# A change to a kernel

A Trainium2 kernel in raw Bass. Each change is traced through the code before it is run; then its result is given, and at the end why.

## The inputs

From the reference program:

~~~python
kernel_name = 'mk_audio_tower_d2_tok_aud1d256_r4_42f6e2'
~~~

The reference program's inputs, by name, type and shape:

~~~text
x: float32 [16, 4096]
L0_attn_Q: float32 [8, 32, 64]
L0_attn_K: float32 [8, 32, 64]
L0_attn_VO: float32 [8, 64, 64]
L0_ffn_gate_w: float32 [64, 16]
L0_ffn_gate_b: float32 [16]
L0_ffn_w1: float32 [16, 64, 128]
L0_ffn_b1: float32 [16, 128]
L0_ffn_w2: float32 [16, 128, 64]
L0_ffn_b2: float32 [16, 64]
L0_ffn_gamma: float32 [64]
L0_ffn_beta: float32 [64]
L1_attn_Wqk: float32 [128, 64]
L1_attn_Wv: float32 [64, 64]
L1_attn_Wpos: float32 [8, 3]
L1_attn_bpos: float32 [8]
L1_attn_Wproj: float32 [64, 64]
L1_attn_bproj: float32 [64]
L1_attn_gating: float32 [8]
L1_ffn_router_w: float32 [8, 64]
L1_ffn_w1: float32 [8, 64, 64]
L1_ffn_b1: float32 [8, 64]
L1_ffn_w2: float32 [8, 64, 64]
L1_ffn_b2: float32 [8, 64]
~~~

## The kernel

This version passes the check below. Parts that the changes do not touch are left out, as marked.

~~~python
from contextlib import ExitStack
import numpy as np
import concourse.bass as bass
from concourse import mybir
ALU = mybir.AluOpType
ACT = mybir.ActivationFunctionType
AX = mybir.AxisListType
F32 = mybir.dt.float32
F32R = mybir.dt.float32r
BF16 = mybir.dt.bfloat16
U32 = mybir.dt.uint32
P = 128
B, SIG = 16, 4096
UP = 4
WIN = 64
NW = 255
HOP = WIN // UP
# ... lines 18 to 20 left out
D = WIN
WALL = 16 * P + 4 * P
Q0, K0, V0 = 0, 256, 512
GATE, ROUTER = slice(1024, 1040), slice(1040, 1048)
QK1, V1 = slice(1048, 1176), slice(1176, 1240)
W64 = 1240
NT = 2 * B
H = 8
PAIRS = H // 2
UNITS = B * PAIRS
CH = 8
TC = NT // CH
EPS = 1e-5
# ... lines 34 to 40 left out
def bc(ap, shape):
    return ap.broadcast_to(shape)
def span(start, n):
    return slice(start, start + n) if isinstance(start, int) else bass.ds(start, n)
class Chain:
    def __init__(self, eng, sem):
        self.eng, self.sem, self.n, self.base = eng, sem, 0, 0
    def __call__(self, ins):
        self.n += 1
        ins.then_inc(self.sem, 1)
        self.eng.wait_ge(self.sem, self.base + self.n)
    def loop(self, body, first, end, per):
        start = self.n
        with self.eng.Fori(first, end) as j:
            self.base = j * per - first * per
            body(j)
            assert self.n - start == per, (self.n - start, per)
            self.base = 0
        self.n = start + per * (end - first)
def tower(nc, x, taps, consts, w_raw, gate_b0, w1_01, b1_0, w2_0, b2_0, gamma,
          split_sel, wpos, wproj, bproj, b1_1, w2_1, b2_1, out):
    with ExitStack() as ctx:
        def sb(name, shape, dt=F32):
            return ctx.enter_context(nc.sbuf_tensor(name, shape, dt))
        ps = ctx.enter_context(nc.psum_tensor("ps", [P, 8, 512], F32))
        res = sb("res", [P, NT, D])
# ... lines 67 to 70 left out
        cst = sb("cst", [P, consts.shape[1]])
        ident_b = sb("ident_b", [P, P], BF16)
        small = sb("small", [P, 4 + H])
        rowsc = sb("rowsc", [P, 3, NT])
        w64 = sb("w64", [P, 3, W64], BF16)
        selqk = sb("selqk", [P, H, 3, P], BF16)
        pexp = sb("pexp", [P, 2, H, 256])
        pmax = sb("pmax", [P, 2, H])
        psum = sb("psum", [P, 2, H])
        wps = sb("wps", [P, P])
        bprojb = sb("bprojb", [P, D])
        gb = sb("gb", [P, 2, D])
        posw = sb("posw", [P, 5, H])
        gbs = sb("gbs", [P, 16])
        b1s = [sb("b1s0", [P, 16]), sb("b1s1", [P, 4])]
        w2s = [sb("w2s0", [P, 16, D]), sb("w2s1", [P, 4, D])]
        wall = sb("wall", [P, 3, WALL], BF16)
        wst = [wall[:, :, 0:16 * P], wall[:, :, 16 * P:WALL]]
        b2p = [sb("b2p0", [P, 3, D], BF16), sb("b2p1", [P, 3, D], BF16)]
# ... lines 90 to 96 stand in the diff
        o_iota = o_dft + P
        o_dist = o_iota + 16
        o_sel0 = o_dist + 2 * 256
        o_sel1 = o_sel0 + 16 * P
        o_neg = o_sel1 + 4 * 2 * 64
        ident = cst[:, o_id:o_id + P]
        dft = cst[:, o_dft:o_dft + P]
        iota = cst[:, o_iota:o_iota + 16]
        dist = cst[:, o_dist:o_dist + 512].rearrange("p (t k) -> p t k", t=2)
        held = []
        def sem(name):
            held.append(nc.alloc_semaphore(name))
            return held[-1]
        def phase(program, *args):
            program(*args)
            nc.clear_and_free_semaphores(held)
            held.clear()
            nc.all_engine_barrier()
        def chain(eng, name):
            return Chain(eng, sem(name))
        def tokens():
# ... lines 118 to 126 left out
            low = spec(4)
            raw, raw_rest = mid[:, 3328:3328 + W64], big[:, 13408:13408 + W64]
            s_raw, s_pw_in, s_z2 = sem("tok_raw_weights_in"), sem("tok_pos_weights_in"), sem("tok_interp1_rest")
# ... lines 130 to 133 left out
            s_sig, s_tw, s_cst, s_w, s_wz = sem("tok_signal_in"), sem("tok_taps_in"), sem("tok_consts_in"), sem("weights_in"), sem("w_zeroed")
            s_z, s_sq, s_kw = [sem("tok_interp0"), sem("tok_interp1")], sem("tok_window_parts"), sem("tok_kernelled")
            s_tr, s_kT, s_ft, s_pw = sem("tok_turned"), sem("tok_turned_out"), sem("tok_ft"), sem("tok_power")
            s_m2, s_mag, s_arg, s_mask = sem("tok_power_sum"), sem("tok_mag"), sem("tok_arg"), sem("tok_mask")
            s_abs, s_log, s_sm = sem("tok_abs"), sem("tok_log"), sem("tok_small")
            with nc.Block() as block:
                def squares(act, g):
                    nc.scalar.activation(power[:, g // 2, 8 * (g % 2):8 * (g % 2) + 8],
                                         ps[:, 2 + g % 2].rearrange("p (b k) -> p b k", b=8), ACT.Square).then_inc(s_pw, 1)
                def interpolate(eng, ch, t, first_b, n):
                    ch.eng.wait_ge(s_tw, 16)
                    bs = slice(first_b, first_b + n)
                    shape = [P, n, HOP, UP]
# ... lines 147 to 273 left out
                def _(pe):
                    pe.wait_ge(s_cst, 16)
                    for g in range(5):
                        if g < 4:
# ... lines 278 to 280 left out
                            for c in range(4):
                                pair = z[:, g // 2, 8 * (g % 2) + 2 * c:8 * (g % 2) + 2 * c + 2].rearrange("p b j -> p (b j)")
# ... lines 283 to 291 left out
        class ColumnParts:
# ... lines 293 to 302 left out
            def high(self, act, c):
                act.wait_ge(self.s_tr, c + 1)
                nc.scalar.activation(self.xa[:, c], ps[:, c % 2], ACT.Copy).then_inc(self.s_hi, 1)
                if not self.copy_on_dve:
                    nc.scalar.activation(self.xb[0:D, c], ps[0:D, c % 2], ACT.Copy).then_inc(self.s_h2, 1)
            def middle(self, act, c):
                act.wait_ge(self.s_r, c + 1)
                nc.scalar.activation(self.xa[D:P, c], column_rest[c % 2][D:P], ACT.Copy).then_inc(self.s_md, 1)
            def rest(self, dve, c):
# ... lines 312 to 319 left out
            def low(self, pool, c):
                pool.wait_ge(self.s_md, c + 1)
                nc.gpsimd.tensor_tensor(self.xb[D:P, c], column_rest[c % 2][D:P], self.xa[D:P, c], ALU.subtract).then_inc(self.s_lo, 1)
        def attention_prep0():
            sq = mid[:, 0:2048].rearrange("p (t d) -> p t d", t=NT)
            xc = mid[:, 2048:4096].rearrange("p (t d) -> p t d", t=NT)
            s_xc, s_sq, s_var, s_sd, s_x2 = (sem(f"a0_{n}") for n in ("centred", "squared", "var", "sd", "normed"))
            s_w, s_b2 = sem("a0_weights_in"), sem("a0_output_biases_in")
            cols = ColumnParts("a0", *columns, copy_on_dve=True)
            half = NT // 2
            halves = [slice(0, half), slice(half, NT)]
            mean, var, sd = rowsc[:, 0], rowsc[:, 1], rowsc[:, 2]
            with nc.Block() as block:
                @block.vector
                def _(dve):
                    link = chain(dve, "a0_dve")
                    for s in halves:
                        link(nc.vector.tensor_reduce(mean[:, s], res[:, s], AX.X, ALU.add))
                        link(nc.vector.tensor_scalar(mean[:, s], mean[:, s], -1.0 / D, None, ALU.mult))
                        nc.vector.tensor_tensor(xc[:, s], res[:, s], bc(mean[:, s].unsqueeze(2), [P, half, D]), ALU.add).then_inc(s_xc, 1)
                    for n, s in enumerate(halves):
                        dve.wait_ge(s_sq, n + 1)
                        link(nc.vector.tensor_reduce(var[:, s], sq[:, s], AX.X, ALU.add))
                        nc.vector.tensor_scalar(var[:, s], var[:, s], 1.0 / D, EPS, ALU.mult, ALU.add).then_inc(s_var, 1)
                    for n, s in enumerate(halves):
# ... lines 345 to 347 left out
                        for c in range(CH // 2 * n, CH // 2 * (n + 1), 2):
                            q = slice(TC * c, TC * c + 2 * TC)
                            shape = [P, 2 * TC, 2, D]
                            nc.vector.tensor_tensor(x2[:, q], bc(xc[:, q].unsqueeze(2), shape), bc(sd[:, q].unsqueeze(2).unsqueeze(3), shape), ALU.mult).then_inc(s_x2, 1)
# ... lines 352 to 357 left out
                def _(act):
# ... lines 359 to 361 left out
                    for n, s in enumerate(halves):
                        act.wait_ge(s_var, n + 1)
                        nc.scalar.activation(sd[:, s], var[:, s], ACT.Sqrt).then_inc(s_sd, 1)
                    for c in range(CH + 1):
                        if c < CH:
                            cols.high(act, c)
                        if c >= 1:
                            cols.middle(act, c - 1)
                @block.tensor
                def _(pe):
                    for c in range(CH):
                        pe.wait_ge(s_x2, c // 2 + 1)
                        cols.turn(pe, c)
                @block.gpsimd
                def _(pool):
                    link = chain(pool, "a0_pool")
                    link(nc.gpsimd.memset(b2p[0][:], 0.0))
                    link(nc.gpsimd.memset(b2p[1][:], 0.0))
                    for L, E3 in ((0, 48), (1, 24)):
                        pool.wait_ge(s_b2, 32)
                        raw_b, rest_b = (mid[0:E3, 4096 + 128 * L + D * n:4096 + 128 * L + D * n + D] for n in range(2))
                        hi, md, lo = (b2p[L][0:E3, n] for n in range(3))
                        link(nc.gpsimd.tensor_copy(hi, raw_b))
# ... lines 385 to 390 stand in the diff
                def _(sp):
                    for L, (E3, src) in enumerate(((48, b2_0), (24, b2_1))):
                        sp.dma_start(mid[0:E3, 4096 + 128 * L:4096 + 128 * L + D], src).then_inc(s_b2, 16)
                    sp.wait_ge(s_b2, 32)
                    n = 0
                    for dst, src in ((w2s[0][:], w2_0), (w2s[1][:], w2_1), (bprojb[:], bproj), (gb[:], gamma_beta)):
                        sp.dma_start(dst, src).then_inc(s_w, 16)
                        n += 16
                    sp.wait_ge(s_w, n)
        class TileNorm:
            def __init__(self, tag, link, work, n):
                self.link, self.n = link, n
                self.xc = work[:, 0:n * D].rearrange("p (t d) -> p t d", t=n)
                self.sq = work[:, n * D:2 * n * D].rearrange("p (t d) -> p t d", t=n)
                st = work[:, 2 * n * D:2 * n * D + 4 * n].rearrange("p (s t) -> p s t", s=4)
                self.sum, self.var, self.rs, self.nh = (st[:, s] for s in range(4))
                self.s_var, self.s_rs, self.s_nh = sem(tag + "_norm_var"), sem(tag + "_norm_rsd"), sem(tag + "_minus_half")
            def start(self):
                nc.vector.memset(self.nh, -0.5).then_inc(self.s_nh, 1)
            def mean(self, tiles):
                self.link(nc.vector.tensor_reduce(self.sum, tiles, AX.X, ALU.add))
                self.link(nc.vector.tensor_scalar(self.sum, self.sum, -1.0 / D, None, ALU.mult))
            def centre(self, tiles):
                self.link(nc.vector.tensor_tensor(self.xc, tiles, bc(self.sum.unsqueeze(2), [P, self.n, D]), ALU.add))
            def square(self):
                self.link(nc.vector.tensor_tensor(self.sq, self.xc, self.xc, ALU.mult))
            def variance(self):
                self.link(nc.vector.tensor_reduce(self.var, self.sq, AX.X, ALU.add))
                nc.vector.tensor_scalar(self.var, self.var, 1.0 / D, EPS, ALU.mult, ALU.add).then_inc(self.s_var, 1)
            def root(self, pool, i):
                pool.wait_ge(self.s_var, i + 1)
                nc.gpsimd.tensor_tensor(self.rs, self.var, self.nh, ALU.pow).then_inc(self.s_rs, 1)
            def scale_twice(self, dve, i, out_):
                dve.wait_ge(self.s_rs, i + 1)
                shape = [P, self.n, 2, D]
                self.link(nc.vector.tensor_tensor(out_, bc(self.xc.unsqueeze(2), shape), bc(self.rs.unsqueeze(2).unsqueeze(3), shape), ALU.mult))
# ... lines 427 to 430 left out
        def attention0():
            scale = D ** -0.5
            pos = [0]
            def take(n):
                a = big[:, pos[0]:pos[0] + n]
                pos[0] += n
                assert pos[0] <= 11264
                return a
# ... lines 439 to 445 left out
            new = take(2 * D).rearrange("p (t d) -> p t d", t=2)
            norm_work = take(512)
            work = take(64)
            quad = lambda n: work[:, 4 * n:4 * n + 4].rearrange("p (j t) -> p j t", j=2)
            mx, minus, total, inverse = quad(0), [quad(1), quad(2)], [quad(3), quad(4)], [quad(5), quad(6)]
            raw = mid[:, 0:WALL]
            rest = mid[:, WALL:2 * WALL]
# ... lines 453 to 464 left out
            norm = TileNorm("L0", link, norm_work, 2)
            part = lambda k: slice(512 * k, 512 * k + 512)
# ... lines 467 to 472 left out
            with nc.Block() as block:
                @block.tensor
                def _(pe):
# ... lines 476 to 524 left out
                    def slot(j, k, do=("unit", "turn", "pv")):
# ... lines 526 to 535 left out
                        if "turn" in do and (not known or U >= 1):
# ... lines 537 to 539 left out
                            turning = p == 2 and (not known or b >= 1)
# ... lines 541 to 564 left out
                def _(act):
                    def project_out(n, b, par):
# ... lines 567 to 571 left out
                        dst = (q32, k32)[n][par].rearrange("p g q -> p (g q)") if n < 2 else val[par][:, n - 2]
                        nc.scalar.activation(dst, M, ACT.Copy).then_inc(s_out, 1)
                    def slot(j, k, do=("unit",)):
# ... lines 575 to 585 left out
                        if "unit" in do:
# ... lines 587 to 589 left out
                            for jj in range(2):
                                for tq in range(2):
                                    last = nc.scalar.activation(e_sb[k % 2][:, jj, tq, 0:NW], S[k % 2][:, jj, tq, 0:NW], ACT.Exp, scale=scale,
                                                                bias=minus[k % 2][:, jj, tq:tq + 1], accum_out=total[k % 2][:, jj, tq:tq + 1])
# ... lines 594 to 681 left out
                def _(pool):
                    def fetch(b, par):
                        if not isinstance(b, int) or b >= 2:
                            pool.wait_ge(s_pr, 4 * (b - 1))
                        nc.gpsimd.tensor_copy(xs[par], xab[:, :, b]).then_inc(s_xs, 1)
# ... lines 687 to 709 left out
                def _(sp):
                    sp.dma_start(raw, w1_01).then_inc(s_raw, 16)
                    sp.wait_ge(s_raw, 16)
# ... lines 713 to 718 left out
        xa = big[:, 0:2048].bitcast(BF16).rearrange("p (c q) -> p c q", c=CH)
        xb = big[:, 2048:4096].bitcast(BF16).rearrange("p (c q) -> p c q", c=CH)
        ct = big[:, 4096:6144].bitcast(BF16).rearrange("p (c q) -> p c q", c=CH)
# ... lines 722 to 734 left out
            s_lg, s_lc = sem(t + "logits"), sem(t + "logits_out")
            s_dv, s_ex, s_c3, s_ctp, s_ct, s_zero = (sem(t + n) for n in ("gap", "gap_exp", "parts", "weights_turned", "weights_ready", "weights_zeroed"))
# ... lines 737 to 766 left out
                    def gap(n):
                        act.wait_ge(s_dv, n + 1)
                        s = slice(half * n, half * n + half)
                        nc.scalar.activation(wts[:, 0, s], wts[:, 0, s], ACT.Exp).then_inc(s_ex, 1)
                    def weights(c):
                        act.wait_ge(s_ctp, c + 1)
                        act.wait_ge(s_zero, 1)
                        nc.scalar.activation(ct[0:E3, c], ps[0:E3, 6 + c % 2, 0:256].bitcast(BF16), ACT.Copy).then_inc(s_ct, 1)
# ... lines 775 to 833 left out
                def _(pool):
                    link = chain(pool, t + "pool")
                    nc.gpsimd.memset(ct, 0.0).then_inc(s_zero, 1)
                    pool.wait_ge(s_zero, 1)
                    for c in range(CH):
                        cols.low(pool, c)
                    pool.wait_ge(cols.s_lo, CH)
                    link(nc.gpsimd.memset(selb[:], 0.0))
                    link(nc.gpsimd.tensor_copy(selb[0:E3, 0:n_sel].rearrange("p e f -> p (e f)"), cst[0:E3, o_sel:o_sel + n_sel * P]))
        def experts(L):
# ... lines 844 to 857 left out
            s_h, s_hid, s_cb, s_wgt, s_w2, s_y = (sem(t + n) for n in ("hidden", "activated", "weights_spread", "weighted", "second_done", "summed"))
            s_ysb, s_yt, s_fin, s_var, s_rs, s_out, s_nh = (sem(t + n) for n in ("sum_in_sbuf", "sum_turned", "added", "var", "rsd", "stored", "half"))
# ... lines 860 to 864 left out
            with nc.Block() as block:
# ... lines 866 to 915 left out
                    def y_out(c):
                        act.wait_ge(s_w2, NS * (c + 1))
                        if not isinstance(c, int) or c >= 1:
                            act.wait_ge(s_yt, c)
                        nc.scalar.activation(y_sb, Y, ACT.Copy).then_inc(s_ysb, 1)
# ... lines 921 to 937 left out
                    def next_norm(c):
                        return [lambda: norm.mean(new), lambda: norm.centre(new), norm.square, norm.variance, lambda: None,
                                lambda: norm.scale_twice(dve, c, x2[:, span(TC * c, TC)])]
# ... lines 941 to 944 left out
                        def total():
                            dve.wait_ge(s_yt, c + 1)
                            link(nc.vector.tensor_tensor(yy, y, x2[:, tl, 0], ALU.add))
                        def mean():
                            link(nc.vector.tensor_reduce(st[:, 0], yy, AX.X, ALU.add))
                            link(nc.vector.tensor_scalar(st[:, 0], st[:, 0], -1.0 / D, None, ALU.mult))
                        def centre():
                            link(nc.vector.tensor_tensor(yy, yy, bc(st[:, 0].unsqueeze(2), shape), ALU.add))
                        def square():
                            link(nc.vector.tensor_tensor(yq, yy, yy, ALU.mult))
                        def variance():
                            link(nc.vector.tensor_reduce(st[:, 1], yq, AX.X, ALU.add))
                            nc.vector.tensor_scalar(st[:, 2], st[:, 1], 1.0 / D, EPS, ALU.mult, ALU.add).then_inc(s_var, 1)
                        def scale():
                            dve.wait_ge(s_rs, c + 1)
                            link(nc.vector.tensor_tensor(yy, yy, bc(st[:, 3].unsqueeze(2), shape), ALU.mult))
                        def gain():
                            link(nc.vector.tensor_tensor(yy, yy, bc(gb[:, 0].unsqueeze(1), shape), ALU.mult))
                        def shift():
                            link(nc.vector.tensor_tensor(yy, yy, bc(gb[:, 1].unsqueeze(1), shape), ALU.add))
                        def add():
                            if L == 0:
                                link(nc.vector.tensor_tensor(new, res[:, tl], yy, ALU.add))
                            nc.vector.tensor_tensor(res[:, tl], res[:, tl], yy, ALU.add).then_inc(s_fin, 1)
                            dve.wait_ge(s_fin, c + 1)
# ... lines 970 to 1004 left out
                        def rsd(c):
                            pool.wait_ge(s_var, c + 1)
                            nc.gpsimd.tensor_tensor(st[:, 3], st[:, 2], nh, ALU.pow).then_inc(s_rs, 1)
# ... lines 1008 to 1017 left out
                    def _(sp):
                        sp.dma_start(raw_sel, split_sel).then_inc(s_sel, 16)
                        sp.wait_ge(s_sel, 16)
                else:
                    @block.sync
                    def _(sp):
                        def store(c):
                            sp.wait_ge(s_fin, c + 1)
                            for tq in range(2):
                                n = P - tq
                                src = res[0:n].rearrange("p (b t) d -> p b t d", t=2)
# ... lines 1029 to 1033 left out
        def attention1():
            scale = (D // H) ** -0.5
            pos = [0]
            def take(n, dt=F32):
                a = big[:, pos[0]:pos[0] + n]
                pos[0] += n
                assert pos[0] <= 8192
                return a if dt == F32 else a.bitcast(dt)
# ... lines 1042 to 1049 left out
            rest = take(256)
# ... lines 1051 to 1058 left out
            new = take(128).rearrange("p (t d) -> p t d", t=2)
# ... lines 1060 to 1066 left out
            Y = ps[:, 7, 288:288 + P].rearrange("p (t d) -> p t d", t=2)
# ... lines 1068 to 1070 left out
            s_OT, s_otr, s_bl, s_oTp, s_oT, s_y, s_fin = (sem("L1_" + n) for n in (
                "outputs_turned", "turned_outputs_read", "blended", "blend_turned", "blend_in_sbuf", "projected", "added"))
            s_zero = sem("L1_max_zeroed")
            link = chain(nc.vector, "L1_dve")
            norm = TileNorm("L1", link, take(512), 2)
# ... lines 1076 to 1079 left out
            with nc.Block() as block:
# ... lines 1081 to 1222 left out
                def _(dve):
                    link.eng = dve
                    def split(b, par):
                        dve.wait_ge(s_qkp, b + 1)
                        if not isinstance(b, int) or b >= 2:
                            dve.wait_ge(s_st, PAIRS * (b - 1))
                        hi, md, lo = (parts[par][:, n] for n in range(3))
                        link(nc.vector.tensor_copy(hi, QK))
                        link(nc.vector.tensor_tensor(rest, QK, hi, ALU.subtract))
                        link(nc.vector.tensor_copy(md, rest))
                        nc.vector.tensor_tensor(lo, rest, md, ALU.subtract).then_inc(s_parts, 1)
# ... lines 1234 to 1242 left out
                    def slot(j, k, do=("unit",)):
# ... lines 1244 to 1253 left out
                        if p == 2 and (not known or 1 <= b <= B):
# ... lines 1255 to 1259 left out
                            shape = [P, 2, H, D // H]
# ... lines 1261 to 1263 left out
                            nc.vector.tensor_tensor(by_head(blend), by_head(OT[:, :, 0:D]), bc(rgate.unsqueeze(3), shape), ALU.mult).then_inc(s_otr, 1)
# ... lines 1265 to 1268 left out
                            nc.vector.tensor_tensor(by_head(blend), by_head(blend), bc(asum.unsqueeze(3), shape), ALU.mult).then_inc(s_bl, 1)
                        if p == 0 and (not known or b >= 2):
                            dve.wait_ge(s_y, b - 1)
# ... lines 1272 to 1274 left out
                            nc.vector.tensor_tensor(rs, rs, hsum, ALU.add).then_inc(s_fin, 1)
                            dve.wait_ge(s_fin, b - 1)
# ... lines 1277 to 1285 left out
                    for n in range(2):
                        nc.vector.memset(mhl[n], 0.0).then_inc(s_zero, 1)
                    dve.wait_ge(s_zero, 2)
# ... lines 1289 to 1298 left out
                def _(pool):
                    def fetch(b, par):
                        if not isinstance(b, int) or b >= 2:
                            pool.wait_ge(s_qkp, b - 1)
                        nc.gpsimd.tensor_copy(xs[par], xab[:, :, b]).then_inc(s_xs, 1)
                    def pad(b, par):
                        if not isinstance(b, int) or b >= 2:
                            pool.wait_ge(s_PV, PAIRS * (b - 1))
                        for c in range(2):
                            last = nc.gpsimd.tensor_copy(v1own[par][:, c, :, 0:D // H],
                                                         vall[:, c, :, b])
                        last.then_inc(s_v, 1)
                    def turn(b, par):
                        fetch(b + 2, par)
                        pad(b, par)
                        if not isinstance(b, int) or b >= 3:
                            norm.root(pool, b - 3)
                    for b in range(2):
                        fetch(b, b)
                        pad(b, b)
                    for b in range(2, 4):
                        fetch(b, b - 2)
                    pool.wait_ge(norm.s_nh, 1)
                    turn(2, 0)
                    turn(3, 1)
                    with pool.Fori(2, B // 2 - 1) as j:
                        turn(2 * j, 0)
                        turn(2 * j + 1, 1)
                    turn(B - 2, 0)
# ... lines 1328 to 1333 stand in the diff
            st = big[:, 4608:4608 + 64]
            pinv = st[:, 0:16].rearrange("p (t h) -> p t h", t=2)
            gt = st[:, 16:24]
            s_v, s_vo, s_g, s_pt, s_ptc = (sem("a1_" + n) for n in ("values", "values_out", "gate_exp", "pos_turned", "pos_turned_out"))
            s_pv, s_pvs, s_pvt, s_pvo, s_pad = (sem("a1_" + n) for n in ("pos_values", "pos_values_in_sbuf", "pos_values_turned", "pos_values_out", "padded"))
            cols = ColumnParts("a1", *columns, copy_on_dve=True)
            with nc.Block() as block:
                @block.tensor
                def _(pe):
                    def pos_turn(h):
                        if h >= 2:
                            pe.wait_ge(s_ptc, h - 1)
                        for n in range(2):
                            for tq in range(2):
                                last = nc.tensor.transpose(ps[:, 4 + h % 2, 256 * n + P * tq:256 * n + P * tq + P], pexp[:, tq, h, P * n:P * n + P], ident)
                        last.then_inc(s_pt, 1)
                    def values(c):
                        pe.wait_ge(cols.s_lo, c + 1)
                        pe.wait_ge(cols.s_h2, c + 1)
# ... lines 1353 to 1378 left out
                    pe.wait_ge(s_ptc, H)
# ... lines 1380 to 1386 left out
                def _(act):
                    nc.scalar.activation(gt, posw[:, 4], ACT.Exp, scale=-1.0).then_inc(s_g, 1)
# ... lines 1389 to 1393 left out
                    for h in range(H):
# ... lines 1395 to 1397 left out
                        nc.scalar.activation(pvT[h % 2], ps[:, 6 + h % 2, 0:256], ACT.Copy).then_inc(s_pvs, 1)
                @block.vector
                def _(dve):
# ... lines 1401 to 1408 left out
                    for c in range(CH + 3):
                        if c < CH:
                            cols.rest(dve, c)
                            dve.wait_ge(s_pt, c + 1)
                            nc.vector.tensor_copy(posT[:, c].rearrange("p c q -> p (c q)"), ps[:, 4 + c % 2]).then_inc(s_ptc, 1)
                        if c >= 3:
                            d = c - 3
                            dve.wait_ge(s_v, d + 1)
                            v = ps[:, 2 + d % 2, 0:TC * D].rearrange("p (b t h d) -> p b t h d", b=2, t=2, h=H)
                            for tk in range(2):
                                last = nc.vector.tensor_copy(vall[:, tk, :, 2 * d:2 * d + 2].rearrange("p h b d -> p b h d"), v[:, :, tk])
                            last.then_inc(s_vo, 1)
                    for h in range(H):
                        dve.wait_ge(s_pvt, h + 1)
                        shape = [P, 2, B, D // H]
                        nc.vector.tensor_tensor(posv[:, :, :, 8 * h:8 * h + 8], ps[:, 4 + h % 2, 0:256].rearrange("p (t b d) -> p t b d", t=2, b=B),
                                                bc(pinv[:, :, h].unsqueeze(2).unsqueeze(3), shape), ALU.mult).then_inc(s_pvo, 1)
                @block.gpsimd
                def _(pool):
                    link = chain(pool, "a1_pad")
                    for n in range(2):
                        link(nc.gpsimd.memset(v1flat[n], 0.0))
                        link(nc.gpsimd.memset(v1flat[n][:, :, D:H * OW:OW + 1], 1.0))
                    for c in range(CH):
                        cols.low(pool, c)
# ... lines 1434 to 1441 stand in the diff
        phase(experts, 1)
def tap_table():
    f = np.float32
    n = (SIG - 1) * UP + 1
    pos = (np.arange(n, dtype=f) / f(n - 1)) * f(SIG - 1)
    i0 = np.floor(pos)
    frac = (pos - i0).astype(f)
    A = f(-0.75)
    table = np.zeros((2 * P, TAPS, WIN), f)
    for k in range(-1, 3):
        at = np.abs(frac - f(k)).astype(f)
        near = ((A + f(2)) * at - (A + f(3))) * at * at + f(1)
        far = ((A * at - f(5) * A) * at + f(8) * A) * at - f(4) * A
        wk = np.where(at <= 1, near, np.where(at < 2, far, f(0))).astype(f)
        for p in range(NW * WIN):
            w, j = divmod(p, WIN)
            o = int(i0[p]) + k - (HOP * w + j // UP)
            assert -2 <= o <= 2 and (o > -2 or j % UP == 0)
# ... lines 1460 to 1462 left out
def constant_table():
    f = np.float32
    ident = np.eye(P, dtype=f)
# ... lines 1466 to 1470 left out
    iota = np.tile(np.arange(16), (P, 1))
# ... lines 1472 to 1475 left out
    for part in range(3):
# ... lines 1477 to 1494 left out
def kernel(**inputs):
# ... lines 1496 to 1520 left out
    for name, v in feeds.items():
        v = np.ascontiguousarray(v)
        arrays[f"in_{name}"] = v
        args.append(nc.dram_tensor(f"in_{name}", v.shape, mybir.dt.from_np(v.dtype), kind="ExternalInput").ap())
    args.append(nc.dram_tensor("out_tokens", (B, NW, D), F32, kind="ExternalOutput").ap())
# ... lines 1526 to 1528 left out
~~~

## The check

Each version is built for the chip and then run in the instruction-level simulator with its race detector on. The run must end, and the outputs must be finite and agree with the reference within bounds. A version can fail by a data race, a semaphore race, a deadlock, NaN or inf, wrong values, a read of memory that it has not written, or a refusal by the build. The simulator fills memory that was never written with NaN and refuses most reads of bytes that still belong to an earlier tile.

## Change 1, to the kernel above

~~~diff
--- before.py
+++ after.py
@@ -90,7 +90,7 @@
         selb = sb("selb", [P, 16, P], BF16)
         big = sb("big", [P, 8 * 2048])
         mid = sb("mid", [P, 6 * 1024])
-        x2 = big[:, 11264:15360].rearrange("p (t a d) -> p t a d", t=NT, a=2)
+        x2 = big[:, 11264:15872].rearrange("p (t a d) -> p t a d", t=NT + TC, a=2)
         column_rest = [big[:, 6144 + 512 * n:6144 + 512 * n + 512] for n in range(2)]
         o_id = 0
         o_dft = o_id + P
@@ -385,6 +385,8 @@
                         link(nc.gpsimd.tensor_tensor(rest_b, raw_b, hi, ALU.subtract))
                         link(nc.gpsimd.tensor_copy(md, rest_b))
                         link(nc.gpsimd.tensor_tensor(lo, rest_b, md, ALU.subtract))
+                    link(nc.gpsimd.memset(selb[:], 0.0))
+                    link(nc.gpsimd.tensor_copy(selb[0:48].rearrange("p e f -> p (e f)"), cst[0:48, o_sel0:o_sel0 + 16 * P]))
                     for c in range(CH):
                         cols.low(pool, c)
                 @block.sync
@@ -1328,6 +1330,332 @@
                     pad(B - 1, 1)
                     for b in range(B - 4, B):
                         norm.root(pool, b)
+        def experts0():
+            E, E3 = 16, 48
+            DEEP = 4
+            LAG = 3
+            READ, TURN_SUM, FINISH = 2, 4, 5
+            COLUMNS, MIDDLE, LOGITS, BEST, COMBINE, WEIGHTS = 4, 6, 8, 9, 10, 14
+            pos = [0]
+            def take(n, dt=F32):
+                a = big[:, pos[0]:pos[0] + n]
+                pos[0] += n
+                assert pos[0] <= 11264
+                return a if dt == F32 else a.bitcast(dt)
+            xa, xb, ct = ([take(256, BF16) for _ in range(2)] for _ in range(3))
+            hid, wgt = ([take(512) for _ in range(DEEP)] for _ in range(2))
+            xf, rest, y_sb = take(512), take(512), take(512)[0:D]
+            yy, yq, new = (take(TC * D).rearrange("p (t d) -> p t d", t=TC) for _ in range(3))
+            st = take(16).rearrange("p (s t) -> p s t", s=4)
+            nh = take(TC)
+            lg, comb, pick = (take(TC * E).rearrange("p (t e) -> p t e", t=TC) for _ in range(3))
+            v8 = take(8 * TC).rearrange("p (t e) -> p t e", t=TC)
+            i8 = take(8 * TC).bitcast(U32).rearrange("p (t e) -> p t e", t=TC)
+            idx = take(2 * TC).rearrange("p (t e) -> p t e", t=TC)
+            wts = take(4 * TC).rearrange("p (e t) -> p e t", e=4)
+            c3 = take(TC * E3 // 2, BF16).rearrange("p (t s e) -> p t s e", t=TC, s=3)
+            norm_work = take(2 * TC * D + 4 * TC)
+            raw_sel = mid[:, 0:H * 3 * P]
+            s_h, s_hid, s_cb, s_wgt, s_w2, s_y = (sem("e0_" + n) for n in ("hidden", "activated", "weights_spread", "weighted", "second_done", "summed"))
+            s_ysb, s_yt, s_fin, s_var, s_rs, s_nh = (sem("e0_" + n) for n in ("sum_in_sbuf", "sum_turned", "added", "var", "rsd", "half"))
+            s_xf, s_tr, s_hi, s_h2, s_r, s_md, s_lo = (sem("e0_" + n) for n in ("x_fetched", "x_turned", "x_hi", "x_hi_again", "x_rest", "x_mid", "x_lo"))
+            s_lg, s_lc, s_dv, s_ex, s_c3, s_ctp, s_ct = (sem("e0_" + n) for n in (
+                "logits", "logits_biased", "gap", "gap_exp", "weight_parts", "weights_turned", "weights_ready"))
+            s_zero, s_sel, s_selb = sem("e0_zeroed"), sem("e0_selectors_in"), sem("e0_selectors")
+            H1, CB, Y, YT = (lambda e: ps[:, e % 2]), (lambda e: ps[:, 2 + e % 2]), ps[0:D, 4], ps[:, 5]
+            X, R = ps[:, 6], ps[:, 7]
+            link = chain(nc.vector, "e0_dve")
+            norm = TileNorm("e0_next", link, norm_work, TC)
+            with nc.Block() as block:
+                @block.tensor
+                def _(pe):
+                    def columns_of(c):
+                        pe.wait_ge(s_xf, c + 1)
+                        if not isinstance(c, int) or c >= 1:
+                            pe.wait_ge(s_r, c)
+                        for k in range(TC):
+                            last = nc.tensor.transpose(X[:, P * k:P * k + P], xf[:, P * k:P * k + P], ident)
+                        last.then_inc(s_tr, 1)
+                    def logits(c, q):
+                        pe.wait_ge(s_lo, c + 1)
+                        if not isinstance(c, int) or c >= 1:
+                            pe.wait_ge(s_ct, c)
+                        for k in range(TC):
+                            for n, src in enumerate((xa, xa, xb)):
+                                last = nc.tensor.matmul(R[:, E * k:E * k + E], src[q][:, P * k:P * k + P], w64[:, n, GATE], start=(n == 0), stop=(n == 2))
+                        last.then_inc(s_lg, 1)
+                    def weights(c):
+                        pe.wait_ge(s_c3, c + 1)
+                        bank = R[0:E3, 0:256].bitcast(BF16)
+                        for k in range(TC):
+                            last = nc.tensor.transpose(bank[:, P * k:P * k + P], c3[:, k].rearrange("p s e -> p (s e)"), ident_b[:])
+                        last.then_inc(s_ctp, 1)
+                    def second(c, q, e, s):
+                        if e == 0 and (not isinstance(c, int) or c >= 1):
+                            pe.wait_ge(s_ysb, c)
+                        pe.wait_ge(s_wgt, s + 1)
+                        last = nc.tensor.matmul(Y, w2s[0][:, e], wgt[e % DEEP], start=(e == 0), stop=(e == E - 1))
+                        if e == 0:
+                            for n in range(3):
+                                last = nc.tensor.matmul(Y, b2p[0][:, n], ct[q], start=False, stop=False)
+                        last.then_inc(s_w2, 1)
+                    def sum_turn(c):
+                        for k in range(TC):
+                            last = nc.tensor.transpose(YT[:, D * k:D * k + D], y_sb[:, P * k:P * k + P], ident[0:D, 0:D])
+                        last.then_inc(s_yt, 1)
+                    def chunk(c, q):
+                        known = isinstance(c, int)
+                        for e in range(E):
+                            s = E * c + e
+                            if e == 0:
+                                pe.wait_ge(s_ct, c + 1)
+                            if not known or s >= 2:
+                                pe.wait_ge(s_hid, s - 1)
+                            for n, src in enumerate((xa, xa, xb)):
+                                last = nc.tensor.matmul(H1(e), wst[0][:, n, P * e:P * e + P], src[q], start=(n == 0), stop=(n == 2))
+                            last.then_inc(s_h, 1)
+                            if not known or s >= 2:
+                                pe.wait_ge(s_wgt, s - 1)
+                            nc.tensor.matmul(CB(e), selb[:, e], ct[q], start=True, stop=True).then_inc(s_cb, 1)
+                            turning = e == TURN_SUM and (not known or c >= 1)
+                            if turning:
+                                pe.wait_ge(s_ysb, c)
+                                if not known or c >= 2:
+                                    pe.wait_ge(s_fin, c - 1)
+                            if e >= LAG:
+                                second(c, q, e - LAG, s - LAG)
+                            elif not known or s >= LAG:
+                                second(c - 1, 1 - q, e - LAG + E, s - LAG)
+                            if turning:
+                                sum_turn(c - 1)
+                            if e == COLUMNS:
+                                columns_of(c + 1)
+                            if e == LOGITS:
+                                logits(c + 1, 1 - q)
+                            if e == WEIGHTS:
+                                weights(c + 1)
+                    columns_of(0)
+                    pe.wait_ge(s_h2, 1)
+                    logits(0, 0)
+                    weights(0)
+                    chunk(0, 0)
+                    chunk(1, 1)
+                    with pe.Fori(1, CH // 2) as j:
+                        chunk(2 * j, 0)
+                        chunk(2 * j + 1, 1)
+                    for e in range(E - LAG, E):
+                        second(CH - 1, 1, e, E * (CH - 1) + e)
+                    pe.wait_ge(s_ysb, CH)
+                    pe.wait_ge(s_fin, CH - 1)
+                    sum_turn(CH - 1)
+                @block.scalar
+                def _(act):
+                    def high(c, q):
+                        act.wait_ge(s_tr, c + 1)
+                        if not isinstance(c, int) or c >= 2:
+                            act.wait_ge(s_h, E * (c - 1))
+                        nc.scalar.activation(xa[q], X, ACT.Copy).then_inc(s_hi, 1)
+                        nc.scalar.activation(xb[q][0:D], X[0:D], ACT.Copy).then_inc(s_h2, 1)
+                    def middle(c, q):
+                        act.wait_ge(s_r, c + 1)
+                        nc.scalar.activation(xa[q][D:P], rest[D:P], ACT.Copy).then_inc(s_md, 1)
+                    def gap(c):
+                        act.wait_ge(s_dv, c + 1)
+                        nc.scalar.activation(wts[:, 0], wts[:, 0], ACT.Exp).then_inc(s_ex, 1)
+                    def weights(c, q):
+                        act.wait_ge(s_ctp, c + 1)
+                        if not isinstance(c, int) or c >= 2:
+                            act.wait_ge(s_cb, E * (c - 1))
+                        nc.scalar.activation(ct[q][0:E3], R[0:E3, 0:256].bitcast(BF16), ACT.Copy).then_inc(s_ct, 1)
+                    def y_out(c):
+                        act.wait_ge(s_w2, E * (c + 1))
+                        if not isinstance(c, int) or c >= 1:
+                            act.wait_ge(s_yt, c)
+                        nc.scalar.activation(y_sb, Y, ACT.Copy).then_inc(s_ysb, 1)
+                    def chunk(c, q):
+                        known = isinstance(c, int)
+                        for e in range(E):
+                            s = E * c + e
+                            act.wait_ge(s_h, s + 1)
+                            if not known or s >= DEEP:
+                                act.wait_ge(s_wgt, s + 1 - DEEP)
+                            nc.scalar.activation(hid[e % DEEP], H1(e), ACT.Relu, bias=b1s[0][:, e:e + 1]).then_inc(s_hid, 1)
+                            if e == READ and (not known or c >= 1):
+                                y_out(c - 1)
+                            if e == COLUMNS + 1:
+                                high(c + 1, 1 - q)
+                            if e == MIDDLE:
+                                middle(c + 1, 1 - q)
+                            if e == COMBINE:
+                                gap(c + 1)
+                            if e == WEIGHTS + 1:
+                                weights(c + 1, 1 - q)
+                    high(0, 0)
+                    middle(0, 0)
+                    gap(0)
+                    act.wait_ge(s_zero, 3)
+                    weights(0, 0)
+                    chunk(0, 0)
+                    chunk(1, 1)
+                    with act.Fori(1, CH // 2) as j:
+                        chunk(2 * j, 0)
+                        chunk(2 * j + 1, 1)
+                    y_out(CH - 1)
+                @block.vector
+                def _(dve):
+                    link.eng = dve
+                    def rests(c, q):
+                        dve.wait_ge(s_hi, c + 1)
+                        dve.wait_ge(s_h2, c + 1)
+                        if not isinstance(c, int) or c >= 1:
+                            dve.wait_ge(s_lo, c)
+                        nc.vector.tensor_tensor(rest[D:P], X[D:P], xa[q][D:P], ALU.subtract).then_inc(s_r, 1)
+                    def best(c):
+                        dve.wait_ge(s_lg, c + 1)
+                        nc.vector.tensor_tensor(lg, R[:, 0:TC * E].rearrange("p (t e) -> p t e", t=TC), bc(gbs[:].unsqueeze(1), [P, TC, E]), ALU.add).then_inc(s_lc, 1)
+                        dve.wait_ge(s_lc, c + 1)
+                        for n in range(TC):
+                            last = nc.vector.max(v8[:, n], lg[:, n])
+                        link(last)
+                        for n in range(TC):
+                            last = nc.vector.max_index(i8[:, n], v8[:, n], lg[:, n])
+                        link(last)
+                        nc.vector.tensor_tensor(wts[:, 0], v8[:, :, 1], v8[:, :, 0], ALU.subtract).then_inc(s_dv, 1)
+                        link(nc.vector.tensor_copy(idx, i8[:, :, 0:2]))
+                    def combine(c):
+                        shape = [P, TC, E]
+                        where = lambda dst, i: nc.vector.tensor_tensor(dst, bc(iota.unsqueeze(1), shape), bc(idx[:, :, i].unsqueeze(2), shape), ALU.is_equal)
+                        times = lambda dst, i: nc.vector.tensor_tensor(dst, dst, bc(wts[:, 2 + i].unsqueeze(2), shape), ALU.mult)
+                        def places():
+                            link(where(comb, 0))
+                            link(where(pick, 1))
+                        def shares():
+                            dve.wait_ge(s_ex, c + 1)
+                            link(nc.vector.tensor_scalar(wts[:, 1], wts[:, 0], 1.0, None, ALU.add))
+                            link(nc.vector.reciprocal(wts[:, 2], wts[:, 1]))
+                            link(nc.vector.tensor_tensor(wts[:, 3], wts[:, 0], wts[:, 2], ALU.mult))
+                        def spread():
+                            link(times(comb, 0))
+                            link(times(pick, 1))
+                            link(nc.vector.tensor_tensor(comb, comb, pick, ALU.add))
+                        def split():
+                            link(nc.vector.tensor_copy(c3[:, :, 0], comb))
+                            link(nc.vector.tensor_tensor(pick, comb, c3[:, :, 0], ALU.subtract))
+                            link(nc.vector.tensor_copy(c3[:, :, 1], pick))
+                            nc.vector.tensor_tensor(c3[:, :, 2], pick, c3[:, :, 1], ALU.subtract).then_inc(s_c3, 1)
+                        return [places, shares, spread, split]
+                    def next_norm(c):
+                        return [lambda: norm.mean(new), lambda: norm.centre(new), norm.square, norm.variance,
+                                lambda: norm.scale_twice(dve, c, x2[:, span(TC * c, TC)])]
+                    def finish(c):
+                        tl = span(TC * c, TC)
+                        shape = [P, TC, D]
+                        def total():
+                            dve.wait_ge(s_yt, c + 1)
+                            link(nc.vector.tensor_tensor(yy, YT[:, 0:TC * D].rearrange("p (t d) -> p t d", t=TC), x2[:, tl, 0], ALU.add))
+                        def mean():
+                            link(nc.vector.tensor_reduce(st[:, 0], yy, AX.X, ALU.add))
+                            link(nc.vector.tensor_scalar(st[:, 0], st[:, 0], -1.0 / D, None, ALU.mult))
+                        def centre():
+                            link(nc.vector.tensor_tensor(yy, yy, bc(st[:, 0].unsqueeze(2), shape), ALU.add))
+                        def square():
+                            link(nc.vector.tensor_tensor(yq, yy, yy, ALU.mult))
+                        def variance():
+                            link(nc.vector.tensor_reduce(st[:, 1], yq, AX.X, ALU.add))
+                            nc.vector.tensor_scalar(st[:, 2], st[:, 1], 1.0 / D, EPS, ALU.mult, ALU.add).then_inc(s_var, 1)
+                        def scale():
+                            dve.wait_ge(s_rs, c + 1)
+                            link(nc.vector.tensor_tensor(yy, yy, bc(st[:, 3].unsqueeze(2), shape), ALU.mult))
+                        def gain():
+                            link(nc.vector.tensor_tensor(yy, yy, bc(gb[:, 0].unsqueeze(1), shape), ALU.mult))
+                        def shift():
+                            link(nc.vector.tensor_tensor(yy, yy, bc(gb[:, 1].unsqueeze(1), shape), ALU.add))
+                        def add():
+                            link(nc.vector.tensor_tensor(new, res[:, tl], yy, ALU.add))
+                            nc.vector.tensor_tensor(res[:, tl], res[:, tl], yy, ALU.add).then_inc(s_fin, 1)
+                            dve.wait_ge(s_fin, c + 1)
+                        return [total, mean, centre, square, variance, lambda: None, scale, gain, shift, add]
+                    def chunk(c, q):
+                        known = isinstance(c, int)
+                        for e in range(E):
+                            s = E * c + e
+                            dve.wait_ge(s_hid, s + 1)
+                            dve.wait_ge(s_cb, s + 1)
+                            if not known or s >= DEEP:
+                                dve.wait_ge(s_w2, s + 1 - DEEP)
+                            nc.vector.tensor_tensor(wgt[e % DEEP], hid[e % DEEP], CB(e), ALU.mult).then_inc(s_wgt, 1)
+                            if e == COLUMNS + 1:
+                                rests(c + 1, 1 - q)
+                            if FINISH <= e < FINISH + 10 and (not known or c >= 1):
+                                finish(c - 1)[e - FINISH]()
+                            if e < 5 and (not known or c >= 2):
+                                next_norm(c - 2)[e]()
+                            if e == BEST:
+                                best(c + 1)
+                            if COMBINE <= e < COMBINE + 4:
+                                combine(c + 1)[e - COMBINE]()
+                    rests(0, 0)
+                    nc.vector.memset(nh, -0.5).then_inc(s_nh, 1)
+                    norm.start()
+                    best(0)
+                    for step in combine(0):
+                        step()
+                    chunk(0, 0)
+                    chunk(1, 1)
+                    def pair(j):
+                        chunk(2 * j, 0)
+                        chunk(2 * j + 1, 1)
+                    link.loop(pair, 1, CH // 2, 2 * (10 + 6 + 3 + 11))
+                    for step in next_norm(CH - 2) + finish(CH - 1) + next_norm(CH - 1):
+                        step()
+                @block.gpsimd
+                def _(pool):
+                    def fetch(c):
+                        if not isinstance(c, int) or c >= 1:
+                            pool.wait_ge(s_tr, c)
+                        nc.gpsimd.tensor_copy(xf, x2[:, span(TC * c, TC)].rearrange("p t a d -> p (t a d)")).then_inc(s_xf, 1)
+                        pool.wait_ge(s_xf, c + 1)
+                    def low(c, q):
+                        pool.wait_ge(s_md, c + 1)
+                        nc.gpsimd.tensor_tensor(xb[q][D:P], rest[D:P], xa[q][D:P], ALU.subtract).then_inc(s_lo, 1)
+                        pool.wait_ge(s_lo, c + 1)
+                    def rsd(c):
+                        pool.wait_ge(s_var, c + 1)
+                        nc.gpsimd.tensor_tensor(st[:, 3], st[:, 2], nh, ALU.pow).then_inc(s_rs, 1)
+                    def chunk(c, q):
+                        known = isinstance(c, int)
+                        if not known or c >= 2:
+                            norm.root(pool, c - 2)
+                            pool.wait_ge(norm.s_rs, c - 1)
+                        if not known or c + 2 <= CH:
+                            fetch(c + 2)
+                        low(c + 1, 1 - q)
+                        if not known or c >= 1:
+                            rsd(c - 1)
+                    fetch(0)
+                    for part in (ct[0], ct[1], x2[:, NT:NT + TC]):
+                        nc.gpsimd.memset(part, 0.0).then_inc(s_zero, 1)
+                        pool.wait_ge(s_zero, 1 if part is ct[0] else 2 if part is ct[1] else 3)
+                    low(0, 0)
+                    fetch(1)
+                    pool.wait_ge(s_sel, 16)
+                    nc.gpsimd.tensor_copy(selqk[:].rearrange("p a s m -> p (a s m)"), raw_sel).then_inc(s_selb, 1)
+                    pool.wait_ge(s_nh, 1)
+                    pool.wait_ge(norm.s_nh, 1)
+                    chunk(0, 0)
+                    chunk(1, 1)
+                    with pool.Fori(1, CH // 2 - 1) as j:
+                        chunk(2 * j, 0)
+                        chunk(2 * j + 1, 1)
+                    chunk(CH - 2, 0)
+                    chunk(CH - 1, 1)
+                    norm.root(pool, CH - 2)
+                    rsd(CH - 1)
+                    norm.root(pool, CH - 1)
+                @block.sync
+                def _(sp):
+                    sp.dma_start(raw_sel, split_sel).then_inc(s_sel, 16)
+                    sp.wait_ge(s_sel, 16)
         def attention_prep1():
             posT = big[:, 0:4096].rearrange("p (h c q) -> p h c q", h=H, c=2)
             pvT = [big[:, 4096 + 256 * n:4352 + 256 * n] for n in range(2)]
@@ -1434,8 +1762,7 @@
         phase(tokens)
         phase(attention_prep0)
         phase(attention0)
-        phase(experts_prep, 0)
-        phase(experts, 0)
+        phase(experts0)
         phase(attention_prep1)
         phase(attention1)
         phase(experts_prep, 1)
~~~

### Trace

**Step 1. The hunks in order.**
- `x2` grows from `big[:, 11264:15360]` to `11264:15872`, 36 tiles instead of 32.
- `attention_prep0`, Pool: a memset of `selb` and a copy from `cst` are added before the `cols.low` loop, both through `link`.
- New `experts0`: about 33 semaphores, scratch from `big`, all eight PSUM banks, six streams including `raw_sel` in `mid` and `selqk`.
- Phase list: `experts_prep, 0` and `experts, 0` are replaced by `experts0`.

**Step 2. Space.** `x2`: 36·128 = 4608, so it ends at 15872 of 16384. The `take` calls: `xa/xb/ct` 1536, `hid/wgt` 4096, `xf/rest/y_sb` 1536, `yy/yq/new` 768, `st` 16, `nh` 4, `lg/comb/pick` 192, `v8/i8` 64, `idx` 8, `wts` 16, `c3` 96, `norm_work` 528. The sum is 8860, under the asserted 11264 and clear of `x2`. `raw_sel` is 3072 of 6144 columns. Banks: H1 0-1, CB 2-3, Y 4, YT 5, X 6, R 7, each used within one 2 KiB bank.

**Step 3. Does `selb` still have a writer?** Yes: the added memset covers it all, and the copy writes rows 0:48 from `o_sel0`, with 16·P columns, as `experts_prep` does for layer 0. Each goes through `link`, so the copy waits for the memset. The phase barrier precedes `experts0`. Other duties of the two removed phases lie partly in lines left out and cannot be checked.

**Step 4. The prologue.** Pool `fetch(0)` gives `s_xf`=1; PE turns into X, `s_tr`=1; ACT `high` gives `s_hi`, `s_h2`; DVE `rests` gives `s_r`; ACT `middle` gives `s_md`; Pool clears `ct[0]`, `ct[1]` and the `x2` pad, then `low` gives `s_lo`=1. PE `logits(0,0)` gives `s_lg`; DVE `best(0)` gives `s_dv`; ACT `gap(0)` gives `s_ex`; `combine(0)` gives `s_c3`; PE `weights(0)`, then ACT after `act.wait_ge(s_zero, 3)` gives `s_ct`=1. No engine waits on something later in its own stream. Rows 48:128 of both `ct` buffers are zero before PE's K=128 read.

**Step 5. Expert ring.** H1: `s_hid ≥ s-1` means the reader of s-2 is done. CB: `s_wgt ≥ s-1` likewise. `hid[e%4]`: ACT waits `s_wgt ≥ s-3`, so product s-4 has read it. `wgt[e%4]`: DVE waits `s_w2 ≥ s-3`, so second matmul s-4 has read it; PE issues that in iteration s-1. At s=10, DVE needs `s_cb`=11 and `s_w2`=7, both reachable before PE blocks on `s_wgt`=8 for s-3=7. The ring has no cycle.

**Step 6. Can Y be overwritten before it is read?** The last second matmul of chunk c comes at e=2 of chunk c+1. ACT `y_out(c)` there waits `s_w2 ≥ 16(c+1)`. PE at e=3 opens the next group only after `s_ysb ≥ c+1`. One group is open in bank 4 at a time, and its three `b2p` matmuls use `start=False`; the Trainium skill's PSUM page says such matmuls add where the bit is set, and the first matmul covers the same columns.

**Step 7. Double buffers `xa`, `xb`, `ct`.** In chunk c, `high(c+1, 1-q)` waits `s_h ≥ 16c`: all H1 matmuls of chunk c-1 are done. `weights(c+1, 1-q)` waits `s_cb ≥ 16c`. Does that also cover the `b2p` reads of `ct`? They issue at e=3, before CB of e=15 in the same chunk, and the skill's TensorE page says matmuls start and complete in program order. Covered. `rest` is guarded by `s_lo`, and X by `s_r`, which follows both ACT reads through `s_hi` and `s_h2`.

**Step 8. R serves two uses.** Logits of c+1 at e=8 wait `s_ct ≥ c+1`, ACT's read of the former weights. DVE `best` reads at e=9. PE transposes at e=14 after `s_c3`, which follows `best`. ACT reads at e=15 after `s_ctp`. Four transposes fill all 512 bf16 columns of rows 0:48. `c3` is rewritten only after `s_lg`, and that logits matmul follows the former transposes on PE.

**Step 9. Middle trip, c=4, across engines.** Pool `root(2)` needs DVE variance at e=3; DVE `scale_twice(2)` at e=4 needs that root. `fetch(6)` needs `s_tr`=6, from PE e=4. `low(5)` needs `s_md`=6, from ACT e=6, after DVE `rests` at e=5, which needs ACT `high` at e=5. PE waits for `s_lo`=6 only at e=8. `rsd(3)` needs DVE variance at e=9; DVE `scale` is at e=11. DVE e=11 also needs `s_ex`=6 from ACT e=10, after `s_dv` at e=9. PE e=14 needs `s_c3` from DVE e=13. Every dependence points backward in iterations, or forward only to work already issuable.

**Step 10. YT and the norms.** `sum_turn(c-1)` at e=4 waits `s_fin ≥ c-1`, so `finish(c-2)` has read YT. `finish(c-1)` occupies e=5..14, its ten functions. `new` is written at e=14 and read by `next_norm` at e=0..1 of the next chunk, before its next write. `x2` chunk c-2 is overwritten only after `total(c-2)` in chunk c-1.

**Step 11. The link count.** `finish`: 1+2+1+1+1+1+1+1+1 = 10. `next_norm`: 2+1+1+1+1 = 6. `best`: 3. `combine`: 2+3+3+3 = 11. Thirty per chunk and sixty per pair, so the assertion in `Chain.loop` holds. Operations outside `link` are closed by `s_lc`, `s_rs`, `s_ex` or `s_fin` before reuse.

**Step 12. Last trip and tail.** In chunk 7, PE, ACT and DVE handle a ninth chunk. Does it read undefined tiles? `fetch(8)` runs in Pool chunk 6 and reads `x2[:, 32:36]`, zeroed with `s_zero`=3 awaited in the prologue. Pool chunk 7 skips `fetch(9)` by `c + 2 <= CH` and still runs `low(8,0)`. Zero input gives finite weights that no expert consumes. Tail: second matmuls 125..127, `y_out(7)`, `sum_turn(7)` after `s_fin`=7, then `root(6)`, `rsd(7)`, `root(7)` match DVE's `next_norm(6)`, `finish(7)`, `next_norm(7)`.

**Step 13. Unawaited increments.** `s_selb` and the ninth `s_ct` have no waiter. Is the clear then unordered? `attention_prep0`, which passes, ends its Pool stream with `cols.low`, whose final `s_lo` no later printed line in that block awaits; its block end must order it. The same block end closes `experts0`.

**Step 14. Operand legality.** GpSimd touches only SBUF. DVE takes at most one PSUM input in `best`, `rests`, `total` and the `wgt` product. The bf16 transpose writes bf16 through a bitcast view, in contiguous pairs.

**Step 15. Weighing.** No fault followed through. The riskiest new access is the ninth chunk's fetch of the `x2` pad, closed by the memset of `x2[:, NT:NT+TC]` and its wait. What remains open is what the removed phases did in lines left out. The forecast is that the version passes.

Verdict before the run: it passes the check (chance of passing: 80 in 100).

### Result

The version passed the check.

## Why change 1 passed

A near version failed with a data race:

~~~text
RaceCondition: Serialization hazard (Pool instruction with Q7 core 0 reading SBUF partitions 64-79 then Pool instruction with Q7 core 4 reading SBUF partitions 64-79): the earlier instruction is Pool instruction #167 and engine Pool is only synchronized with Pool instructions through #166 when the current instruction issues; two Q7 cores both reading, or both writing, the same 16 SBUF partitions at the same time can corrupt data and hang the Pool engine (seen on trn2 hardware). Make the Pool engine wait for the earlier instruction's completion before it issues the current one.
Earlier instruction:
[cut]
~~~

From that version to this one:

~~~diff
--- before.py
+++ after.py
@@ -1615,7 +1615,9 @@
                             pool.wait_ge(s_tr, c)
                         nc.gpsimd.tensor_copy(xf, x2[:, span(TC * c, TC)].rearrange("p t a d -> p (t a d)")).then_inc(s_xf, 1)
+                        pool.wait_ge(s_xf, c + 1)
                     def low(c, q):
                         pool.wait_ge(s_md, c + 1)
                         nc.gpsimd.tensor_tensor(xb[q][D:P], rest[D:P], xa[q][D:P], ALU.subtract).then_inc(s_lo, 1)
+                        pool.wait_ge(s_lo, c + 1)
                     def rsd(c):
                         pool.wait_ge(s_var, c + 1)
@@ -1625,4 +1627,5 @@
                         if not known or c >= 2:
                             norm.root(pool, c - 2)
+                            pool.wait_ge(norm.s_rs, c - 1)
                         if not known or c + 2 <= CH:
                             fetch(c + 2)
~~~

The easiest place to break it is the Pool stream of `experts0`. `low` starts at partition 64 (`rest[D:P]`, D = 64), so its Q7 core 0 serves partitions 64-79. `fetch`, the memsets, `norm.root` and `rsd` start at partition 0, so core 4 serves those same partitions.

The deciding rule comes from the message: two cores both reading, or both writing, the same 16 partitions need a wait for completion between them. The Trainium skill's GPSIMD page states that consecutive Pool instructions are no barrier between cores.

In the near version Pool never waited on `s_lo`, and nothing ordered `low(0, 0)` before `fetch(1)`. The message has core 0 reading first, then core 4. Likely that is `low(0, 0)` followed by `fetch(1)`, whose `s_tr` wait precedes it in the chain. `pool.wait_ge(s_lo, c + 1)` closes this order. `low` before `rsd` was already ordered indirectly: the variance behind `s_var` waits for the `s_cb` of e=9, and PE issues that matmul after its own `s_lo` wait in `logits`.

The reverse order is closed by `pool.wait_ge(s_xf, c + 1)`. In chunk 7 `fetch` is skipped; there `pool.wait_ge(norm.s_rs, c - 1)` separates `norm.root(pool, 5)` from `low(8, 0)` directly, although the `s_md` wait of `low` already follows that root through DVE's `s_rs` wait in `scale_twice` and the later `rests`. The prologue memsets already wait on `s_zero`, and the new `selb` operations in `attention_prep0` go through `link` before `cols.low`. No run shows the reverse pairs failing alone.

On a chip. No chip run of this version is shown, and a pass in the simulator leaves that open.

The trace in hindsight. The forecast was right, but no step examined the hazard that decided the near version. Step 9 covered the Pool stream only for semaphore progress, and step 14 only checked that GpSimd touches SBUF; neither noticed that `low` starts at partition 64.

Step 1 is false in "six streams": `experts0` has five, on tensor, scalar, vector, gpsimd and sync.

Step 11 is false in "Operations outside `link` are closed by s_lc, s_rs, s_ex or s_fin": `rests` is closed through `s_lo`, the last `split` subtract through `s_c3` and the PE's later `s_lg`, and the `wgt` product through `s_w2`. The counts 10, 6, 3, 11 and 60 recount correctly.

Step 13's "its block end must order it" was a guess. The pass settles, for the simulator, that guess and the doubt in step 15 about duties of the removed phases in lines left out.

To carry over. When a Pool stream mixes instructions starting at partition 64 with ones starting at partition 0, map each to its Q7 cores and check for a completion wait wherever the start changes, including trips where a conditional instruction is skipped.
